# A change to a kernel

A Trainium2 kernel in raw Bass. Each change is traced through the code before it is run; then its result is given, and at the end why.

## The inputs

The reference program's inputs, by name, type and shape:

~~~text
L0_attn_a_x: float32 [2, 1024, 128]
L0_attn_a_wq: float32 [128, 1024]
L0_attn_a_wk: float32 [128, 256]
L0_attn_a_wv: float32 [128, 256]
L0_attn_a_wo: float32 [1024, 128]
L0_attn_b_W_qkv: float32 [128, 3072]
L0_attn_b_W_out: float32 [1024, 128]
L0_ffn_wqkv: float32 [2, 128, 1536]
L0_ffn_q_scale: float32 [2, 64]
L0_ffn_k_scale: float32 [2, 64]
L0_ffn_wo: float32 [2, 512, 128]
L0_ffn_ln_g: float32 [2, 128]
L0_ffn_ln_b: float32 [2, 128]
L0_ffn_w1: float32 [2, 128, 682]
L0_ffn_b1: float32 [2, 682]
L0_ffn_w2: float32 [2, 341, 128]
L0_ffn_b2: float32 [2, 128]
L1_attn_a_w_qkv: float32 [128, 384]
L1_attn_a_b_qkv: float32 [384]
L1_attn_a_w_proj: float32 [128, 128]
L1_attn_a_b_proj: float32 [128]
L1_attn_b_ln1_g: float32 [128]
L1_attn_b_ln1_b: float32 [128]
L1_attn_b_Wqkv: float32 [128, 384]
L1_attn_b_bqkv: float32 [384]
L1_attn_b_Wo: float32 [128, 128]
L1_attn_b_bo: float32 [128]
L1_attn_b_ln2_g: float32 [128]
L1_attn_b_ln2_b: float32 [128]
L1_attn_b_W1: float32 [128, 512]
L1_attn_b_b1: float32 [512]
L1_attn_b_W2: float32 [512, 128]
L1_attn_b_b2: float32 [128]
L1_ffn_gate_w: bfloat16 [32, 128]
L1_ffn_bias: float32 [32]
L1_ffn_W1: bfloat16 [32, 128, 64]
L1_ffn_W3: bfloat16 [32, 128, 64]
L1_ffn_W2: bfloat16 [32, 64, 128]
L1_ffn_sw1: bfloat16 [64, 128]
L1_ffn_sw3: bfloat16 [64, 128]
L1_ffn_sw2: bfloat16 [128, 64]
L2_attn_a_Wq: float32 [128, 128]
L2_attn_a_bq: float32 [128]
L2_attn_a_Wk: float32 [128, 128]
L2_attn_a_bk: float32 [128]
L2_attn_a_Wv: float32 [128, 128]
L2_attn_a_bv: float32 [128]
L2_attn_b_Wq: float32 [128, 128]
L2_attn_b_bq: float32 [128]
L2_attn_b_Wk: float32 [128, 128]
L2_attn_b_bk: float32 [128]
L2_attn_b_Wv: float32 [128, 128]
L2_attn_b_bv: float32 [128]
L2_attn_b_Wo: float32 [128, 128]
L2_attn_b_bo: float32 [128]
L2_ffn_W1: float32 [512, 128]
L2_ffn_b1: float32 [512]
L2_ffn_W2: float32 [128, 512]
L2_ffn_b2: float32 [128]
L2_ffn_scale: float32 []
L3_attn_a_k: float32 [1, 512, 128]
L3_attn_a_v: float32 [1, 512, 128]
L3_attn_a_scale_factor: float32 [1]
L3_attn_a_dropout_p: float32 [1]
L3_attn_b_W_dq: float32 [64, 128]
L3_attn_b_W_uq: float32 [128, 64]
L3_attn_b_W_dkv: float32 [64, 128]
L3_attn_b_W_uk: float32 [128, 64]
L3_attn_b_W_uv: float32 [128, 64]
L3_attn_b_W_o: float32 [128, 128]
L3_ffn_q_node_w: float32 [15, 128]
L3_ffn_q_node_b: float32 [15]
L3_ffn_q_w1: float32 [16, 128, 64]
L3_ffn_q_b1: float32 [16, 64]
L3_ffn_q_w2: float32 [16, 64, 128]
L3_ffn_q_b2: float32 [16, 128]
L3_ffn_k_node_w: float32 [15, 128]
L3_ffn_k_node_b: float32 [15]
L3_ffn_k_w1: float32 [16, 128, 64]
L3_ffn_k_b1: float32 [16, 64]
L3_ffn_k_w2: float32 [16, 64, 128]
L3_ffn_k_b2: float32 [16, 128]
L3_ffn_v_node_w: float32 [15, 128]
L3_ffn_v_node_b: float32 [15]
L3_ffn_v_w1: float32 [16, 128, 64]
L3_ffn_v_b1: float32 [16, 64]
L3_ffn_v_w2: float32 [16, 64, 128]
L3_ffn_v_b2: float32 [16, 128]
~~~

## The kernel

This version passes the check below. Parts that the changes do not touch are left out, as marked.

~~~python
from contextlib import ExitStack, contextmanager
import numpy as np
import concourse.bass as bass
from concourse import mybir
F32 = mybir.dt.float32
BF16 = mybir.dt.bfloat16
ALU = mybir.AluOpType
ACT = mybir.ActivationFunctionType
AX_X = mybir.AxisListType.X
P = 128
S = 1024
NT = S // P
HALF = 512
NH = S // HALF
# ... lines 15 to 18 left out
class Core:
    def __init__(self, nc, ctx, dram):
        self.nc, self.ctx, self.dram = nc, ctx, dram
        self.sems = {}
        def sb(name, shape, dt=F32):
            return ctx.enter_context(nc.sbuf_tensor(name, shape, dt))
        self.sb = sb
        self.X = sb("residual", [P, NT, P])
        self.Y = sb("normalised", [P, NT, P])
        self.H = sb("shifted", [P, NT, P])
        self.XT = sb("x_t", [P, S])
        self.QT, self.KT = sb("q_t", [P, S]), sb("k_t", [P, S])
        self.QB, self.KB = sb("q_t_bf16", [P, S], BF16), sb("k_t_bf16", [P, S], BF16)
# ... lines 32 to 42 stand in the diff
        self.HT = sb("hidden_t", [P, 4, S])
        self.rest = self.HT[:, 0:2, :]
        self.top = self.HT[:, 2, :].bitcast(BF16).rearrange("p (n s) -> p n s", n=2)
# ... lines 46 to 52 stand in the diff
        self.W1E, self.W2E = sb("w_up_eff", [P, 4, P]), sb("w_down_eff", [P, 4, P])
        self.WB = sb("w_bf16", [P, 3, P], BF16)
        self.SEL = sb("pick_rows", [GATE_ROWS, P])
        self.gcols = sb("gain_bias", [P, 4])
        self.gates = sb("gates", [P, NT, GATE_ROWS])
# ... lines 58 to 63 left out
        self.probs = sb("probs_t", [P, 3, HALF])
        self.negmax = sb("neg_max", [P, 2, 4], BF16)
        self.negmax_row = sb("neg_max_row", [P, 2, HALF], BF16)
        self.rden = sb("rden", [P, 4, 1])
        self.odd = sb("odd_scaled", [P, 9])
        self.ident, self.identb = sb("ident", [P, P]), sb("ident_bf16", [P, P], BF16)
        self.masks = sb("masks", [P, 6, P], BF16)
        self.before = sb("before", [P, P])
        self.block1 = sb("block_ones", [P, P])
        self.pick8 = sb("pick8", [P, 8, P])
        self.ones = sb("ones", [P, HALF])
        self.first = sb("first_rows", [P, 3, P], BF16)
        self.rep = sb("replicate", [P, 4, P])
        self.coef = sb("piece_coefs", [P, 4])
        self.rope64 = sb("rope64", [P, 2, S])
        self.rope8 = sb("rope8", [P, 2, S])
        self.xpos = sb("xpos", [P, 4, S])
        self.PS = ctx.enter_context(nc.psum_tensor("psum", [P, 8, HALF], F32))
    def banks(self, first, n=2):
        return self.PS[:, first:first + n, :].rearrange("p b n -> p (b n)")
    def tiles(self, first):
        return self.banks(first).rearrange("p (t d) -> p t d", d=P)
    @contextmanager
    def stage(self, *names):
# ... lines 88 to 96 left out
def one(ap, i):
    v = ap[bass.ds(i, 1)]
    names = "abcd"[:len(v.shape) - 1]
    if len(names) == 1:
        return v
    return v.rearrange(f"z {' '.join(names)} -> (z {names[0]}) {' '.join(names[1:])}")
def load_constants(c):
# ... lines 104 to 117 stand in the diff
            dve.memset(c.negmax_row[:, :, :], 0.0).then_inc(const_set, 1)
            dve.memset(c.carry[0][:, :], 0.0).then_inc(const_set, 1)
            dve.memset(c.carry[1][:, :], 0.0).then_inc(const_set, 1)
            dve.wait_ge(loaded, 16 * (len(todo) + 3))
# ... lines 122 to 128 stand in the diff
        def _(sp):
            sp.dma_start(c.X[:, :, :], one(c.dram["x"], b).rearrange("(t p) d -> p t d", p=P)).then_inc(loaded, 16)
            sp.wait_ge(loaded, 16)
def store_x(c, b):
    with c.stage("x_stored") as (block, stored):
        @block.sync
        def _(sp):
            sp.dma_start(one(c.dram["out"], b).rearrange("(t p) d -> p t d", p=P), c.X[:, :, :]).then_inc(stored, 16)
            sp.wait_ge(stored, 16)
def add_to(c, target, part):
    with c.stage("added") as (block, added):
        @block.vector
        def _(dve):
            dve.tensor_tensor(target[:, :, :], target[:, :, :], part, ALU.add).then_inc(added, 1)
# ... lines 143 to 145 left out
        def _(dve):
            dve.tensor_copy(c.H[:, :, 0:64], src[:, :, 0:64]).then_inc(done, 1)
            dve.memset(c.H[0:1, 0:1, 64:P], 0.0).then_inc(done, 1)
        @block.sync
        def _(sp):
            sp.dma_start(c.H[1:P, :, 64:P], src[0:P - 1, :, 64:P]).then_inc(moved, 16)
            sp.dma_start(c.H[0:1, 1:NT, 64:P], src[P - 1:P, 0:NT - 1, 64:P]).then_inc(moved, 16)
            sp.wait_ge(moved, 32)
def norm_and_turn(c, src, norm=None, gains=None, shift=False):
    with c.stage("ln_loaded", "ln_stats_done", "ln_aggr_done", "ln_root", "ln_rstd_done",
# ... lines 156 to 158 left out
        tiles = c.tiles(0)
        if gains is not None:
            @block.sync
            def _(sp):
                sp.dma_start(c.gcols[:, 0:2], gains).then_inc(loaded, 16)
# ... lines 164 to 180 left out
        def _(pe):
            for t in range(NT):
                if norm is not None:
                    pe.wait_ge(normed, t + 1)
                pe.transpose(tiles[:, t, :], src_t[:, t, :], c.ident[:, :]).then_inc(turned, 1)
        @block.scalar
        def _(act):
# ... lines 188 to 198 left out
            for h in range(NH):
                act.wait_ge(turned, (h + 1) * (NT // NH))
                part = c.XT[:, h * HALF:(h + 1) * HALF]
                if gains is None:
                    act.activation(part, c.banks(0)[:, h * HALF:(h + 1) * HALF], ACT.Copy).then_inc(out_done, 1)
                else:
                    act.activation(part, c.banks(0)[:, h * HALF:(h + 1) * HALF], ACT.Identity,
                                   bias=c.gcols[:, 1:2], scale=c.gcols[:, 0:1]).then_inc(out_done, 1)
class Heads:
    def __init__(self, dim, n, rows, scale, mode, keys=S):
        self.dim, self.n, self.rows, self.scale, self.mode = dim, n, rows, scale, mode
        self.key_tiles = keys // P
    def v(self, c, tile, h):
        w = self.dim + 1
        return c.VA[:, tile, h * w:(h + 1) * w]
    def sees(self, q):
        return {"full": (0, self.key_tiles), "causal": (0, q + 1), "window": (max(q - 1, 0), q + 1)}[self.mode]
    def mask(self, q, k, turned):
        if self.mode == "causal" and q == k:
            return int(turned)
        if self.mode == "window":
            return (2 if q == k else 4) + int(turned)
        return None
def clear_v(c, dim=64):
    with c.stage("ones_set") as (block, ones_set):
        @block.vector
        def _(dve):
            dve.memset(c.VA[:, :, :], 0.0 if dim == 8 else 1.0).then_inc(ones_set, 1)
# ... lines 227 to 232 stand in the diff
    with c.stage("w_loaded", "projected", "rope_one", "rope_two", "rope_sum", "squared", "norm_summed",
                 "norm_root", "norm_clip", "norm_inv", "evacuated", "v_out", "b_loaded") as \
            (block, loaded, projected, one_done, two_done, summed, squared, norm_summed, norm_root,
             norm_clip, norm_inv, evacuated, v_out, b_loaded):
# ... lines 237 to 240 left out
        def v_to(h):
            at = h * (32 if heads.dim == 8 else heads.dim + 1)
# ... lines 243 to 246 left out
        def _(sp):
            sp.dma_start(c.W[:, 0:slots, :], w).then_inc(loaded, 16)
            if bias is not None:
                cols, row = bias
                sp.dma_start(c.bcols[:, 0:slots - 1], cols).then_inc(b_loaded, 16)
                sp.dma_start(c.vbias[:, :], row.partition_broadcast(P)).then_inc(b_loaded, 16)
        @block.tensor
        def _(pe):
            pe.wait_ge(loaded, 16)
            for s in range(slots - 1):
# ... lines 257 to 259 left out
                mm.then_inc(projected, 1)
# ... lines 261 to 271 left out
            tiles = c.tiles(0)
# ... lines 273 to 276 left out
        def _(dve):
            for n, (out, _) in enumerate(outs):
                dve.wait_ge(projected, step * (n + 1))
                straight = c.banks(2 * step * n)
# ... lines 281 to 288 left out
                across = c.banks(2 * step * n + 2)
# ... lines 290 to 345 left out
def attend(c, heads, out_at):
    units = [(h, half) for h in range(heads.n) for half in range(NH)]
    QPH = HALF // P
    pitch = P // heads.n
    work = []
    for u, (h, half) in enumerate(units):
# ... lines 352 to 356 left out
    first = [min(i for i, x in enumerate(work) if x[0] == u) for u in range(len(units))] + [len(work)]
    RING = QPH + 1
    first_index = {32: 0, 64: 1, 128: 2}[pitch]
    with c.stage("rows_ready", "rows_read", "scores_ready", "probs_ready", "pv_done",
# ... lines 361 to 454 left out
        def _(dve):
# ... lines 456 to 469 left out
            def divide(u):
                h, half = units[u]
# ... lines 472 to 497 left out
def project_out(c, target, w, bias=None):
    with c.stage("wo_loaded", "ctx_turned", "ctx_out", "y_ready", "y_added") as \
            (block, loaded, turned, ctx_out, y_ready, y_added):
        @block.sync
        def _(sp):
            sp.dma_start(c.WO[:, :], w).then_inc(loaded, 16)
            if bias is not None:
                sp.dma_start(c.vbias[:, :], bias.partition_broadcast(P)).then_inc(loaded, 16)
        @block.tensor
        def _(pe):
            for t in range(NT):
                pe.transpose(c.tiles(0)[:, t, :], c.CTX[:, t, :], c.ident[:, :]).then_inc(turned, 1)
            pe.wait_ge(loaded, 32 if bias is not None else 16)
            for t in range(NT):
                if t % (NT // NH) == 0:
                    pe.wait_ge(ctx_out, t // (NT // NH) + 1)
                pe.matmul(c.tiles(2)[:, t, :], c.CT[:, t * P:(t + 1) * P], c.WO[:, :],
                          start=True, stop=True).then_inc(y_ready, 1)
        @block.scalar
        def _(act):
            for h in range(NH):
                act.wait_ge(turned, (h + 1) * (NT // NH))
                act.activation(c.CT[:, h * HALF:(h + 1) * HALF], c.PS[:, h, :], ACT.Copy).then_inc(ctx_out, 1)
        @block.vector
        def _(dve):
            if bias is not None:
                dve.wait_ge(loaded, 32)
                dve.tensor_tensor(target[:, :, :], target[:, :, :], c.vbias[:, None, :].to_broadcast([P, NT, P]),
                                  ALU.add).then_inc(y_added, 1)
                dve.wait_ge(y_added, 1)
            for h in range(NH):
# ... lines 529 to 565 stand in the diff
        project(c, one(w, pair), heads, rope=rope, xpos=xpos)
        attend(c, heads, pair_out(c))
        project_out(c, target, one(wo, pair))
def attention8(c, w, bias, mode, rope=None):
    heads = Heads(8, 4, 32, 8.0 ** -0.5, mode)
    clear_v(c, 8)
    with c.nc.Fori(0, 4) as group:
        project(c, one(w, group), heads, bias=None if bias is None else (one(bias[0], group), bias[1][bass.ds(group, 1)].rearrange("z n -> (z n)")),
                rope=rope)
        attend_four(c, heads, group)
def attend_four(c, heads, group):
    QPH = HALF // P
    ROWS, TOP = 96, 100
    items = [(j, side) for j in range(4) for side in range(2)]
    sources = ((c.QT, c.QS), (c.KT, c.KS))
    uses = []
    for u in range(NH):
        for h in range(4):
            for j in range(QPH):
                lo, hi = heads.sees(u * QPH + j)
# ... lines 586 to 589 left out
    work = []
    for u in range(NH):
        for k in range(heads.key_tiles):
            cols = [j for j in range(QPH) if heads.sees(u * QPH + j)[0] <= k < heads.sees(u * QPH + j)[1]]
            if cols:
                work.append((u, k, cols[0], cols[-1] + 1))
    first = [min(i for i, x in enumerate(work) if x[0] == u) for u in range(NH)] + [len(work)]
    with c.stage("replicated", "top_done", "rest_done", "mid_done", "pieces_done", "rows_ready", "rows_read",
# ... lines 598 to 601 left out
        def item_banks(n):
            return 2 * (n % 3)
        @block.tensor
        def _(pe):
            def replicate(n):
                j, side = items[n]
# ... lines 608 to 613 left out
            def row_scores(i):
# ... lines 615 to 789 left out
def mlp(c, target, w1, b1, w2, b2, chunks, gated, batch_weights=False):
# ... lines 791 to 796 left out
        def _(sp):
            if not batch_weights:
                sp.dma_start(W1[:, 0:n_up, :], w1).then_inc(loaded, 16)
                sp.dma_start(W2[:, 0:chunks, :], w2).then_inc(loaded, 16)
            sp.dma_start(c.bcols[:, 0:n_up], b1).then_inc(b_loaded, 16)
            sp.dma_start(c.vbias[:, :], b2.partition_broadcast(P)).then_inc(b_loaded, 16)
# ... lines 803 to 843 left out
def experts(c, i, w, w2, sel, rows, bias=None, cast=False, add_tokens=None, add_turned=None):
# ... lines 845 to 859 left out
            def _(pool):
                pool.wait_ge(loaded, 48)
                pool.tensor_copy(c.W1[:, 0:2, :], c.WB[:, 0:2, :]).then_inc(cast_done, 1)
                pool.tensor_copy(c.W2[:, 0, :], c.WB[:, 2, :]).then_inc(cast_done, 1)
# ... lines 864 to 890 left out
        def _(act):
            for h in range(NH):
                act.wait_ge(up, h + 1)
                act.activation(c.HT[:, 1, h * HALF:(h + 1) * HALF], c.PS[:, 3 * h, :],
                               ACT.Silu if ups == 2 else ACT.Relu).then_inc(acted, 1)
# ... lines 896 to 920 left out
        def _(pe):
            for t in range(NT):
                pe.transpose(c.banks(0)[0:rows, t * P:(t + 1) * P], c.gates[:, t, 0:rows],
                             c.ident[:, :]).then_inc(turned, 1)
        @block.scalar
        def _(act):
            act.wait_ge(turned, NT)
            act.activation(c.gatesT[0:rows, :], c.banks(0)[0:rows, :], ACT.Copy).then_inc(out_done, 1)
# ... lines 929 to 936 left out
        def _(sp):
            sp.dma_start(c.WB[:, 0, 0:EXPERTS], d["moe_gate"]).then_inc(loaded, 16)
            sp.dma_start(c.ebias[:, :], d["moe_bias"].partition_broadcast(P)).then_inc(loaded, 16)
        @block.gpsimd
        def _(pool):
            pool.wait_ge(loaded, 32)
            pool.tensor_copy(c.W1[:, 0, 0:EXPERTS], c.WB[:, 0, 0:EXPERTS]).then_inc(cast_done, 1)
# ... lines 944 to 963 left out
        def _(act):
            act.wait_ge(logits, 1)
            act.activation(score, c.PS[:, 0, 0:NT * EXPERTS].rearrange("p (t e) -> p t e", e=EXPERTS),
                           ACT.Sigmoid).then_inc(sigm, 1)
# ... lines 968 to 1011 left out
        def _(sp):
            sp.dma_start(c.W1[:, 0, 0:LEAVES - 1], node_w).then_inc(loaded, 16)
            sp.dma_start(c.B1[:, 0, 0:LEAVES - 1], node_b).then_inc(loaded, 16)
# ... lines 1015 to 1047 left out
def leaf_bias(c, b2, turned=None, tokens=None):
    with c.stage("b2_loaded", "b2_done", "b2_out") as (block, loaded, done, out_done):
        @block.sync
        def _(sp):
            sp.dma_start(c.SEL[0:LEAVES, :], b2).then_inc(loaded, 16)
# ... lines 1053 to 1065 left out
        def _(act):
            act.wait_ge(done, 1)
            if turned is not None:
                act.activation(turned[:, :], c.banks(0), ACT.Copy).then_inc(out_done, 1)
            else:
                act.activation(tokens, c.tiles(0), ACT.Copy).then_inc(out_done, 1)
def shorten_q_k(c, keys=S):
    with c.stage("short_q", "short_k") as (block, short_q, short_k):
        @block.scalar
        def _(act):
            act.activation(c.QB[:, :], c.QT[:, :], ACT.Copy).then_inc(short_q, 1)
        @block.vector
        def _(dve):
            dve.tensor_copy(c.KB[:, 0:keys], c.KT[:, 0:keys]).then_inc(short_k, 1)
def whole_out(c):
    return lambda h, half: c.CTX[:, 4 * half:4 * half + 4, :]
def local_transformer(c):
    d = c.dram
    norm_and_turn(c, c.X, norm=c.Y)
    for layer in range(2):
        norm_and_turn(c, c.Y, shift=True)
        with c.stage("qk_scales") as (block, loaded):
            @block.sync
# ... lines 1089 to 1095 stand in the diff
    add_to(c, c.X, c.Y[:, :, :])
def mixture(c, n):
    d = c.dram
    norm_and_turn(c, c.X, norm=c.Y)
# ... lines 1100 to 1104 left out
    norm_and_turn(c, c.X, norm=c.Y)
    norm_and_turn(c, c.Y, norm=c.H, gains=d["l1b_ln1"])
    attention8(c, d["l1b_w"], (d["l1b_b"], d["l1b_bv"]), "causal", rope=c.rope8)
    project_out(c, c.Y, d["l1b_wo"], d["l1b_bo"])
    norm_and_turn(c, c.Y, norm=c.H, gains=d["l1b_ln2"])
    mlp(c, c.Y, d["l1b_w1"], d["l1b_b1"], d["l1b_w2"], d["l1b_b2"], 4, False)
    add_to(c, c.X, c.Y[:, :, :])
def adapted_mlp(c):
    d = c.dram
    norm_and_turn(c, c.X, norm=c.Y)
    with c.stage("lora_loaded", "lora_scaled", "lora_rows", "lora_sum") as (block, loaded, scaled, rows, summed):
        @block.sync
        def _(sp):
            sp.dma_start(c.W1[:, 0:4, :], d["l2f_w1"]).then_inc(loaded, 16)
            sp.dma_start(c.W2[:, :, :], d["l2f_w2"]).then_inc(loaded, 16)
            sp.dma_start(c.odd[:, 8:9], d["l2f_scale"].partition_broadcast(P)).then_inc(loaded, 16)
        @block.tensor
        def _(pe):
            for j in range(8):
                pe.matmul(c.tiles(0)[:, j, :], c.pick8[:, j, :], c.Y[:, 0, :], start=True, stop=True).then_inc(rows, 1)
# ... lines 1125 to 1141 left out
    heads = Heads(P, 1, P, P ** -0.5, "causal")
    norm_and_turn(c, c.X, norm=c.Y)
# ... lines 1144 to 1150 left out
    heads = Heads(P, 1, P, 1.0, "full", keys=keys)
    norm_and_turn(c, c.X, norm=c.Y)
# ... lines 1153 to 1155 left out
        def _(sp):
            sp.dma_start(c.W1[:, 0:4, :], d["l3a_k"].rearrange("(t p) d -> p t d", p=P)).then_inc(loaded, 16)
            sp.dma_start(c.VA[:, 0:4, 0:P], d["l3a_v"].rearrange("(t p) d -> p t d", p=P)).then_inc(v_in, 16)
            sp.wait_ge(v_in, 16)
        @block.vector
        def _(dve):
            dve.wait_ge(loaded, 16)
            for t in range(4):
                dve.tensor_scalar(c.W1E[:, t, :], c.W1[:, t, :], c.XT[:, 256 * t:256 * t + 1], None,
                                  ALU.mult).then_inc(k_scaled, 1)
        @block.tensor
        def _(pe):
            for t in range(4):
                pe.wait_ge(k_scaled, t + 1)
                pe.transpose(c.PS[:, 0, t * P:(t + 1) * P], c.W1E[:, t, :], c.ident[:, :]).then_inc(turned, 1)
        @block.scalar
        def _(act):
            act.activation(c.QT[:, :], c.XT[:, :], ACT.Copy).then_inc(k_out, 1)
            act.wait_ge(turned, 4)
            act.activation(c.KT[:, 0:keys], c.PS[:, 0, :], ACT.Copy).then_inc(k_out, 1)
# ... lines 1176 to 1180 left out
    heads = Heads(P, 1, P, P ** -0.5, "full")
    norm_and_turn(c, c.X, norm=c.Y)
    clear_v(c)
    for name, turned in (("q", c.QT), ("k", c.KT), ("v", None)):
# ... lines 1185 to 1193 left out
def latent_attention(c):
    d = c.dram
    norm_and_turn(c, c.X, norm=c.Y)
    with c.stage("lat_loaded", "lat_mm", "lat_out", "lat_zero", "lat_stored") as (block, loaded, mm_done, out_done, zeroed, stored):
# ... lines 1198 to 1203 left out
        def _(sp):
            for dst, src in ((dq, "dq"), (uqT, "uqT"), (dkv, "dkv"), (uk, "uk"), (uv, "uv"), (woT, "woT")):
                sp.dma_start(dst, d[f"l3b_{src}"]).then_inc(loaded, 16)
            sp.wait_ge(out_done, 6)
            sp.dma_start(d["scratch_w"].rearrange("g p s n -> p g s n"), wide).then_inc(stored, 16)
            sp.wait_ge(stored, 16)
# ... lines 1210 to 1221 left out
        def _(dve):
            dve.memset(wide, 0.0).then_inc(zeroed, 1)
            dve.wait_ge(mm_done, 1)
            dve.tensor_copy(aT, c.PS[:, 0, 0:P]).then_inc(out_done, 1)
            dve.wait_ge(mm_done, 2)
            dve.tensor_copy(veT, c.PS[0:64, 1, 0:P]).then_inc(out_done, 1)
            dve.wait_ge(mm_done, 4)
            dve.tensor_copy(keT, c.PS[0:64, 3, 0:P]).then_inc(out_done, 1)
            dve.wait_ge(zeroed, 1)
            dve.wait_ge(mm_done, 6)
            for s, bank in enumerate((2, 4, 5)):
                for g in range(4):
                    ins = dve.tensor_copy(wide[:, g, s, :].rearrange("p (h w) -> p h w", w=32)[:, :, 0:8],
                                          c.PS[:, bank, 32 * g:32 * g + 32].rearrange("p (h e) -> p h e", e=8))
                ins.then_inc(out_done, 1)
    attention8(c, d["scratch_w"], None, "causal")
    add_to(c, c.X, c.CTX[:, :, :])
def network(nc, dram):
    with ExitStack() as ctx:
# ... lines 1241 to 1243 left out
        def gqa():
            norm_and_turn(c, c.X, norm=c.Y)
            attention64(c, c.X, d["l0a_w"], d["l0a_wo"], 8, "causal", 0.125, rope=c.rope64)
        def mha():
            norm_and_turn(c, c.X, norm=c.Y)
            clear_v(c)
# ... lines 1250 to 1263 stand in the diff
            project_out(c, c.X, d["l1a_wo"], d["l1a_bo"])
        def small_causal():
            norm_and_turn(c, c.X, norm=c.Y)
            attention8(c, d["l2b_w"], (d["l2b_b"], d["l2b_bv"]), "causal")
# ... lines 1268 to 1278 left out
def constants():
# ... lines 1280 to 1295 left out
    rep, coef = np.zeros((P, 4, P), f), np.zeros((P, 4), f)
    for a in range(3):
        for b in range(3):
            for n in range(8):
                row = 32 * a + 8 * b + n
                coef[row] = (a >= 1, a == 2, b >= 1, b == 2)
# ... lines 1302 to 1308 stand in the diff
    fr = t[None, :] * frequencies(64)[:, None]
    cos, sin = np.cos(fr), np.sin(fr)
    out["c_rope64"] = np.stack([np.tile(cos, (4, 1)), np.concatenate([-sin, sin] * 2)], 1).astype(f)
    base = ((np.arange(0, 64, 2, dtype=f) + f(0.4 * 64)) / f(1.4 * 64)).astype(f)
    power = ((t - f(S // 2)) / f(32)).astype(f)
    scale = np.power(base[:, None], power[None, :]).astype(f)
    out["c_xpos"] = np.stack([np.tile(cos * scale, (4, 1)), np.concatenate([-sin * scale, sin * scale] * 2),
# ... lines 1316 to 1318 left out
    rope8 = np.zeros((4, 32, 2, S), f)
    rope8[:, 0:8, 0] = np.tile(np.cos(fr8), (2, 1))
    rope8[:, 0:8, 1] = np.concatenate([-np.sin(fr8), np.sin(fr8)])
    out["c_rope8"] = rope8.reshape(P, 2, S)
    for name, rows in (("c_sel34", GATE_ROWS), ("c_sel16", LEAVES)):
# ... lines 1324 to 1328 left out
    return out
def swap_halves(w, dim):
    lead = w.shape[:-1]
    v = w.reshape(*lead, -1, 2, dim // 2)
# ... lines 1333 to 1338 stand in the diff
    for s, w in enumerate(parts):
        out[:, :, s, :, 0:8] = w.reshape(rows, 4, 4, 8).transpose(1, 0, 2, 3)
    return out.reshape(4, rows, len(parts), P)
def by_chunks(w, n):
    return np.ascontiguousarray(w.reshape(n, P, w.shape[-1]).transpose(1, 0, 2))
def layouts(a):
    d = {"x": a["L0_attn_a_x"]}
    def small_biases(name, q_k, v):
        d[name] = by_fours([b.reshape(1, P) for b in q_k])[:, 0].transpose(0, 2, 1)
        d[name + "v"] = by_fours([v.reshape(1, P)])[:, 0, 0]
# ... lines 1349 to 1358 stand in the diff
    for n in range(2):
        w = a["L0_ffn_wqkv"][n]
        q, k, v = w[:, 0:512], w[:, 512:1024], w[:, 1024:]
        stacks["w"].append(by_pairs([q, swap_halves(q, 64), k, swap_halves(k, 64), v], 4))
        stacks["wo"].append(a["L0_ffn_wo"][n].reshape(4, P, P))
        qs, ks = a["L0_ffn_q_scale"][n], a["L0_ffn_k_scale"][n]
        stacks["scales"].append(np.stack([np.tile(s, 2) for s in (qs, swap_halves(qs, 64), ks, swap_halves(ks, 64))], 1))
# ... lines 1366 to 1376 left out
    for name, parts in stacks.items():
# ... lines 1378 to 1438 left out
~~~

## The check

Each version is built for the chip and then run in the instruction-level simulator with its race detector on. The run must end, and the outputs must be finite and agree with the reference within bounds. A version can fail by a data race, a semaphore race, a deadlock, NaN or inf, wrong values, a read of memory that it has not written, or a refusal by the build. The simulator fills memory that was never written with NaN and refuses most reads of bytes that still belong to an earlier tile.

## Change 1, to the kernel above

~~~diff
--- before.py
+++ after.py
@@ -32,11 +32,15 @@
         self.T1, self.T2 = sb("turned", [P, S]), sb("squares", [P, S])
         self.VA = sb("v_and_ones", [P, NT, 136])
         self.QS, self.KS = sb("q_pieces", [P, 4, S], BF16), sb("k_pieces", [P, 4, S], BF16)
+        self.K3 = sb("k_third", [P, 2, S], BF16)
+        self.onehot = sb("onehot", [P, 4])
+        self.coef64 = sb("piece_coefs64", [P, 3])
         self.probs8 = sb("probs8_t", [P, 3, 4, HALF])
         self.rowmax = sb("row_max", [P, 2, 4, 4, 2])
         self.negmax8 = sb("neg_max8", [P, 2, 4, 4], BF16)
         self.out8 = sb("out8_t", [P, 2, HALF])
         self.rden8 = sb("rden8", [P, 2, 4, 4])
+        self.wrows = self.probs8[:, 0, :, :].rearrange("p a (m n) -> p (a m) n", n=P)
         self.vbias = sb("v_bias", [P, P])
         self.bcols = sb("bias_columns", [P, 6])
         self.CTX, self.CT = sb("context", [P, NT, P]), sb("context_t", [P, S])
@@ -46,7 +50,7 @@
         self.mid = self.HT[:, 3, :].bitcast(BF16).rearrange("p (n s) -> p n s", n=2)
         self.stats, self.mv = sb("ln_stats", [P, NT, 6]), sb("ln_mean_var", [P, NT, 2])
         self.rstd = sb("ln_rstd", [P, NT, 2])
-        self.W, self.B = sb("w_qkv", [P, 5, P]), sb("b_qkv", [1, 5, P])
+        self.W = sb("w_qkv", [P, 9, P])
         self.WO, self.BO = sb("w_out", [P, P]), sb("b_out", [1, P])
         self.W1, self.B1 = sb("w_up", [P, 6, P]), sb("b_up", [1, 6, P])
         self.W2, self.B2 = sb("w_down", [P, 4, P]), sb("b_down", [1, P])
@@ -104,14 +108,14 @@
     d = c.dram
     with c.stage("const_loaded", "const_set") as (block, loaded, const_set):
         todo = [(c.ident, d["c_ident"]), (c.before, d["c_before"]), (c.block1, d["c_block1"]),
-                (c.pick8, d["c_pick8"]), (c.rep, d["c_rep"]), (c.coef, d["c_coef"]), (c.rope64, d["c_rope64"]), (c.rope8, d["c_rope8"]), (c.xpos, d["c_xpos"])]
+                (c.pick8, d["c_pick8"]), (c.rep, d["c_rep"]), (c.coef, d["c_coef"]), (c.coef64, d["c_coef64"]), (c.rope64, d["c_rope64"]), (c.rope8, d["c_rope8"]), (c.xpos, d["c_xpos"])]
         @block.sync
         def _(sp):
             for dst, src in todo:
                 sp.dma_start(dst[:], src).then_inc(loaded, 16)
             sp.dma_start(c.H[:, 0:6, :], d["c_masks"]).then_inc(loaded, 16)
             sp.dma_start(c.Y[:, 0:3, :], d["c_first"]).then_inc(loaded, 16)
-            sp.dma_start(c.HT[96:100, :, :], d["c_onehot"]).then_inc(loaded, 16)
+            sp.dma_start(c.onehot[96:100, :], d["c_ident"][0:4, 0:4]).then_inc(loaded, 16)
         @block.vector
         def _(dve):
             dve.memset(c.ones[:, :], 1.0).then_inc(const_set, 1)
@@ -122,7 +126,6 @@
             dve.tensor_copy(c.identb[:, :], c.ident[:, :]).then_inc(const_set, 1)
             dve.tensor_copy(c.masks[:, :, :], c.H[:, 0:6, :]).then_inc(const_set, 1)
             dve.tensor_copy(c.first[:, :, :], c.Y[:, 0:3, :]).then_inc(const_set, 1)
-            dve.tensor_copy(c.KS[96:100, :, :], c.HT[96:100, :, :]).then_inc(const_set, 1)
 def load_x(c, b):
     with c.stage("x_loaded") as (block, loaded):
         @block.sync
@@ -227,6 +230,8 @@
             if dim == 8:
                 dve.wait_ge(ones_set, 1)
                 dve.memset(c.VA[:, :, 8:P:32], 1.0).then_inc(ones_set, 1)
+                dve.tensor_copy(c.KS[96:100, :, :], c.onehot[96:100, :, None].to_broadcast([4, 4, S])
+                                ).then_inc(ones_set, 1)
 def project(c, w, heads, bias=None, rope=None, xpos=None):
     turned = rope is not None or xpos is not None
     slots = 5 if turned else 3
@@ -529,37 +534,313 @@
                 dve.wait_ge(y_ready, (h + 1) * (NT // NH))
                 t = slice(h * (NT // NH), (h + 1) * (NT // NH))
                 dve.tensor_tensor(target[:, t, :], target[:, t, :], c.tiles(2)[:, t, :], ALU.add).then_inc(y_added, 1)
-def project_rows_out(c, pair):
-    per_row = 1024 // 64
-    w = c.HT[:, 0:2, :].rearrange("p a (m n) -> p (a m) n", n=P)
-    by_place = c.CT[:, :].rearrange("p (m r) -> p r m", m=per_row)
-    with c.stage("ctx_turned", "ctx_out", "y_ready", "y_added") as (block, turned, ctx_out, y_ready, y_added):
+def attend_pair(c, pair, w, mode, scale, rope=None, xpos=None, target=None, wo=None):
+    heads = Heads(64, 2, 64, scale, mode)
+    turned = rope is not None or xpos is not None
+    per_item = 2 if turned else 1
+    items = [(h, side) for h in range(2) for side in range(2)]
+    ring = 2 if turned else 4
+    slots = 4 * per_item + 1
+    QPH = HALF // P
+    units = [(half, h) for half in range(NH) for h in range(2)]
+    USES = QPH + 1
+    work = []
+    for u, (half, h) in enumerate(units):
+        for k in range(heads.key_tiles):
+            cols = [j for j in range(QPH) if heads.sees(half * QPH + j)[0] <= k < heads.sees(half * QPH + j)[1]]
+            if cols:
+                work.append((u, k, cols[0], cols[-1] + 1))
+    first = [min(i for i, x in enumerate(work) if x[0] == u) for u in range(len(units))] + [len(work)]
+    rows_mode = target is None
+    pieces = ((c.QS[:, 0:2, :], c.QS[:, 2:4, :]), (c.KS[:, 0:2, :], c.KS[:, 2:4, :], c.K3))
+    PER_ROW = 1024 // 64
+    row_w = c.wrows
+    by_place = c.CT[:, :].rearrange("p (m r) -> p r m", m=PER_ROW)
+    def item_banks(n):
+        return 2 * per_item * (n % ring)
+    v_banks = item_banks(4)
+    with c.stage("w_loaded", "projected", "turn_one", "turn_two", "turn_sum", "top_done", "rest_done", "piece2_done",
+                 "pieces_done", "v_out", "rows_ready", "rows_read", "scores_ready", "probs_ready", "pv_done",
+                 "rden_done", "out_done", "ctx_turned", "ctx_out", "y_ready", "y_added", "wo_loaded",
+                 "nat_ready", "nat_square", "nat_sum", "norm_step", "norm_root", "norm_turned", "norm_rows",
+                 "norm_wide") as \
+            (block, w_loaded, projected, turn_one, turn_two, turn_sum, top_done, rest_done, piece2_done,
+             pieces_done, v_out, rows_ready, rows_read, scores_ready, probs_ready, pv_done,
+             rden_done, out_done, ctx_turned, ctx_out, y_ready, y_added, wo_loaded,
+             nat_ready, nat_square, nat_sum, norm_step, norm_root, norm_turned, norm_rows, norm_wide):
+        @block.sync
+        def _(sp):
+            sp.dma_start(c.W[:, 0:slots, :], one(w, pair)).then_inc(w_loaded, 16)
+            if not rows_mode:
+                sp.dma_start(c.WO[:, :], one(wo, pair)).then_inc(wo_loaded, 16)
         @block.tensor
         def _(pe):
-            for t in range(NT):
-                pe.transpose(c.tiles(0)[:, t, :], c.CTX[:, t, :], c.ident[:, :]).then_inc(turned, 1)
-            pe.wait_ge(ctx_out, NH)
-            for h in range(2):
-                on = slice(64 * h, 64 * h + 64)
-                for m in range(per_row):
-                    mm = pe.matmul(c.PS[on, 2, 0:P], c.CT[on, 64 * m:64 * m + 64], w[on, m, :],
-                                   start=m == 0, stop=m == per_row - 1)
+            def item(n):
+                if n >= ring:
+                    pe.wait_ge(rest_done, n - ring + 1)
+                for s in range(per_item):
+                    for h in range(NH):
+                        mm = pe.matmul(c.PS[:, item_banks(n) + 2 * s + h, :], c.W[:, per_item * n + s, :],
+                                       c.XT[:, h * HALF:(h + 1) * HALF], start=True, stop=True)
+                mm.then_inc(projected, 1)
+            def values():
+                pe.wait_ge(rest_done, 5 - ring)
+                for t in range(NT):
+                    mm = pe.matmul(c.tiles(v_banks)[:, t, :], c.XT[:, t * P:(t + 1) * P], c.W[:, slots - 1, :],
+                                   start=True, stop=True)
+                mm.then_inc(projected, 1)
+            def row_scores(u, j):
+                half, h = units[u]
+                q = half * QPH + j
+                use = u * USES + j
+                lo, hi = heads.sees(q)
+                if use >= 2:
+                    pe.wait_ge(rows_read, use - 1)
+                k = lo
+                while k < hi:
+                    n = 1
+                    masked = heads.mask(q, k, False)
+                    while (masked is None and k + n < hi and (k + n - lo) % QPH and
+                           heads.mask(q, k + n, False) is None):
+                        n += 1
+                    col = (k - lo) % QPH * P
+                    out = c.PS[:, 2 * (use % 2) + (k - lo) // QPH, col:col + n * P]
+                    mm = pe.matmul(out, pieces[0][0][:, h, q * P:(q + 1) * P], pieces[1][0][:, h, k * P:(k + n) * P],
+                                   start=True, stop=masked is None)
+                    if masked is not None:
+                        mm = pe.matmul(out, c.identb[:, :], c.masks[:, masked, :], start=False, stop=True)
+                    k += n
+                mm.then_inc(rows_ready, 1)
+            def max_row(u):
+                use = u * USES + QPH
+                pe.wait_ge(rows_read, use)
+                for j in range(QPH):
+                    mm = pe.matmul(c.PS[0:1, 2 * (use % 2), j * P:(j + 1) * P], c.negmax[:, u % 2, j:j + 1],
+                                   c.identb[:, :], start=True, stop=True)
+                mm.then_inc(rows_ready, 1)
+            def scores(n):
+                u, k, lo, hi = work[n]
+                half, h = units[u]
+                if n >= 2:
+                    pe.wait_ge(probs_ready, n - 1)
+                if n == first[u]:
+                    pe.wait_ge(rows_read, (u + 1) * USES)
+                out = c.PS[:, 4 + n % 2, lo * P:hi * P]
+                q0 = half * HALF
+                for i, (qp, kp) in enumerate(((0, 0), (1, 1), (0, 2))):
+                    pe.matmul(out, pieces[1][kp][:, h, k * P:(k + 1) * P],
+                              pieces[0][qp][:, h, q0 + lo * P:q0 + hi * P], start=i == 0, stop=False)
+                for j in range(lo, hi):
+                    masked = heads.mask(half * QPH + j, k, True)
+                    if masked is not None:
+                        pe.matmul(c.PS[:, 4 + n % 2, j * P:(j + 1) * P], c.identb[:, :], c.masks[:, masked, :],
+                                  start=False, stop=False)
+                mm = pe.matmul(out, c.first[:, 2, :], c.negmax_row[:, u % 2, lo * P:hi * P], start=False, stop=True)
+                mm.then_inc(scores_ready, 1)
+            def weighted(n):
+                u, k, lo, hi = work[n]
+                half, h = units[u]
+                pe.wait_ge(probs_ready, n + 1)
+                if n == first[u] and u >= 1:
+                    pe.wait_ge(out_done, u)
+                for j in range(lo, hi):
+                    mm = pe.matmul(c.PS[:, 6, j * 65:(j + 1) * 65], c.probs[:, n % 3, j * P:(j + 1) * P],
+                                   heads.v(c, k, h), start=n == first[u] and j == lo,
+                                   stop=k + 1 == heads.sees(half * QPH + j)[1], skip_group_check=True)
+                mm.then_inc(pv_done, 1)
+            def turn_context(half):
+                pe.wait_ge(out_done, 2 * (half + 1))
+                if half:
+                    pe.wait_ge(y_added, half)
+                for j in range(QPH):
+                    mm = pe.transpose(c.PS[:, 7, j * P:(j + 1) * P], c.CTX[:, half * QPH + j, :], c.ident[:, :])
+                mm.then_inc(ctx_turned, 1)
+            def project_context(half):
+                pe.wait_ge(ctx_out, half + 1)
+                if rows_mode:
+                    n = 32
+                    for h in range(2):
+                        on = slice(64 * h, 64 * h + 64)
+                        at = 64 * h + n * half
+                        for m in range(PER_ROW):
+                            mm = pe.matmul(c.PS[at:at + n, 7, 0:P], c.CT[on, 64 * m + n * half:64 * m + n * half + n],
+                                           row_w[on, m, :], start=m == 0, stop=m == PER_ROW - 1)
+                        mm.then_inc(y_ready, 1)
+                    return
+                pe.wait_ge(wo_loaded, 16)
+                for j in range(QPH):
+                    t = half * QPH + j
+                    mm = pe.matmul(c.PS[:, 7, j * P:(j + 1) * P], c.CT[:, t * P:(t + 1) * P], c.WO[:, :],
+                                   start=True, stop=True)
                 mm.then_inc(y_ready, 1)
+            pe.wait_ge(w_loaded, 16)
+            for n in range(len(items)):
+                item(n)
+            values()
+            pe.wait_ge(v_out, 1)
+            pe.wait_ge(rest_done, 4)
+            pe.wait_ge(pieces_done, 4)
+            for j in range(QPH):
+                row_scores(0, j)
+            max_row(0)
+            for u in range(len(units)):
+                ahead = list(range(QPH)) if u + 1 < len(units) else []
+                for n in range(first[u], first[u + 1]):
+                    scores(n)
+                    if ahead and ((n - first[u]) % 2 == 1 or first[u + 1] - first[u] < 8):
+                        row_scores(u + 1, ahead.pop(0))
+                    if n > first[u]:
+                        weighted(n - 1)
+                    if u == 2 and n == first[u] + 1:
+                        turn_context(0)
+                    if u == 2 and n == first[u] + 3:
+                        project_context(0)
+                while ahead:
+                    row_scores(u + 1, ahead.pop(0))
+                if u + 1 < len(units):
+                    max_row(u + 1)
+                weighted(first[u + 1] - 1)
+            turn_context(1)
+            project_context(1)
         @block.scalar
         def _(act):
-            rows = S // per_row // NH
-            for h in range(NH):
-                act.wait_ge(turned, (h + 1) * (NT // NH))
-                act.activation(by_place[:, h * rows:(h + 1) * rows, :],
-                               c.PS[:, h, :].rearrange("p (r m) -> p r m", m=per_row), ACT.Copy).then_inc(ctx_out, 1)
+            def source(n):
+                return c.rest[:, n % 2, :] if turned else c.banks(item_banks(n))
+            def top(n):
+                h, side = items[n]
+                act.wait_ge(turn_sum if turned else projected, n + 1)
+                if side == 0:
+                    if n >= 2:
+                        act.wait_ge(rest_done, n - 1)
+                    act.activation(c.top[:, 0, :], source(n), ACT.Copy, scale=c.coef64[:, 0:1]).then_inc(top_done, 1)
+                else:
+                    act.activation(pieces[1][0][:, h, :], source(n), ACT.Copy).then_inc(top_done, 1)
+            def second(n):
+                h, side = items[n]
+                act.wait_ge(rest_done, n + 1)
+                dst = pieces[0][0] if side == 0 else pieces[1][1]
+                act.activation(dst[:, h, :], c.rest[:, n % 2, :], ACT.Copy).then_inc(piece2_done, 1)
+            for n in range(len(items) + 1):
+                if n < len(items):
+                    top(n)
+                if n:
+                    second(n - 1)
+            act.wait_ge(projected, 5)
+            act.activation(c.VA[:, :, 0:130].rearrange("p t (h w) -> p t h w", h=2)[:, :, :, 0:64],
+                           c.tiles(v_banks).rearrange("p t (h w) -> p t h w", h=2), ACT.Copy).then_inc(v_out, 1)
+            def context_out(half):
+                act.wait_ge(ctx_turned, half + 1)
+                if rows_mode:
+                    act.activation(by_place[:, 32 * half:32 * half + 32, :],
+                                   c.PS[:, 7, :].rearrange("p (r m) -> p r m", m=PER_ROW), ACT.Copy).then_inc(ctx_out, 1)
+                else:
+                    act.activation(c.CT[:, half * HALF:(half + 1) * HALF], c.PS[:, 7, :], ACT.Copy).then_inc(ctx_out, 1)
+            for n, (u, k, lo, hi) in enumerate(work):
+                act.wait_ge(scores_ready, n + 1)
+                if n >= 3:
+                    act.wait_ge(pv_done, n - 2)
+                act.activation(c.probs[:, n % 3, lo * P:hi * P], c.PS[:, 4 + n % 2, lo * P:hi * P], ACT.Exp,
+                               scale=scale).then_inc(probs_ready, 1)
+                if u == 2 and n == first[u] + 2:
+                    context_out(0)
+            context_out(1)
         @block.vector
         def _(dve):
-            dve.wait_ge(y_ready, 2)
-            tile = c.X[:, bass.ds(pair, 1), :].rearrange("p z d -> p (z d)")
-            dve.tensor_tensor(tile, tile, c.PS[:, 2, 0:P], ALU.add).then_inc(y_added, 1)
+            def turn(n):
+                x = c.rest[:, n % 2, :]
+                side = items[n][1]
+                straight, across = c.banks(item_banks(n)), c.banks(item_banks(n) + 2)
+                dve.wait_ge(projected, n + 1)
+                if n >= 2:
+                    dve.wait_ge(pieces_done, n - 1)
+                if xpos is None:
+                    dve.tensor_tensor(x, straight, rope[:, 0, :], ALU.mult).then_inc(turn_one, 1)
+                    dve.tensor_tensor(c.T1[:, :], across, rope[:, 1, :], ALU.mult).then_inc(turn_two, 1)
+                dve.wait_ge(turn_one, n + 1)
+                dve.wait_ge(turn_two, n + 1)
+                dve.tensor_tensor(x, x, c.T1[:, :], ALU.add).then_inc(turn_sum, 1)
+            def rest(n):
+                h, side = items[n]
+                x = c.rest[:, n % 2, :]
+                source = x if turned else c.banks(item_banks(n))
+                dve.wait_ge(top_done, n + 1)
+                if n >= 2:
+                    dve.wait_ge(pieces_done, n - 1)
+                if side == 0:
+                    dve.tensor_tensor(x, source, c.top[:, 0, :], ALU.subtract).then_inc(rest_done, 1)
+                else:
+                    dve.scalar_tensor_tensor(x, pieces[1][0][:, h, :], c.coef64[:, 2:3], source,
+                                             ALU.mult, ALU.add).then_inc(rest_done, 1)
+            def third(n):
+                h, side = items[n]
+                x = c.rest[:, n % 2, :]
+                dve.wait_ge(piece2_done, n + 1)
+                if side == 0:
+                    dve.scalar_tensor_tensor(pieces[0][1][:, h, :], pieces[0][0][:, h, :], c.coef64[:, 1:2], x,
+                                             ALU.mult, ALU.add).then_inc(pieces_done, 1)
+                else:
+                    dve.tensor_tensor(pieces[1][2][:, h, :], x, pieces[1][1][:, h, :],
+                                      ALU.subtract).then_inc(pieces_done, 1)
+            for n in range(len(items) + 1):
+                if turned and n < len(items):
+                    turn(n)
+                if n and turned:
+                    third(n - 1)
+                if n < len(items):
+                    rest(n)
+                if n and not turned:
+                    third(n - 1)
+            def maxima(u):
+                half, h = units[u]
+                for j in range(QPH):
+                    use = u * USES + j
+                    lo, hi = heads.sees(half * QPH + j)
+                    dve.wait_ge(rows_ready, use + 1)
+                    dve.tensor_reduce(c.negmax[:, u % 2, j:j + 1], c.banks(2 * (use % 2))[:, 0:(hi - lo) * P],
+                                      AX_X, ALU.max, negate=True).then_inc(rows_read, 1)
+                use = u * USES + QPH
+                dve.wait_ge(rows_ready, use + 1)
+                if u >= 2:
+                    dve.wait_ge(scores_ready, first[u - 1])
+                dve.tensor_copy(c.negmax_row[0:1, u % 2, :], c.PS[0:1, 2 * (use % 2), :]).then_inc(rows_read, 1)
+            def divide(u):
+                half, h = units[u]
+                dve.wait_ge(pv_done, first[u + 1])
+                if u:
+                    dve.wait_ge(out_done, u)
+                o = c.PS[:, 6, 0:QPH * 65].rearrange("p (q w) -> p q w", w=65)
+                dve.reciprocal(c.rden[:, :, :], o[:, :, 64:65]).then_inc(rden_done, 1)
+                dve.wait_ge(rden_done, u + 1)
+                dve.tensor_tensor(c.CTX[:, half * QPH:(half + 1) * QPH, 64 * h:64 * h + 64], o[:, :, 0:64],
+                                  c.rden[:, :, :].to_broadcast([P, QPH, 64]), ALU.mult).then_inc(out_done, 1)
+            def add_out(half):
+                if rows_mode:
+                    dve.wait_ge(y_ready, 2 * (half + 1))
+                    for h in range(2):
+                        at = 64 * h + 32 * half
+                        tile = c.X[at:at + 32, bass.ds(pair, 1), :].rearrange("p z d -> p (z d)")
+                        ins = dve.tensor_tensor(tile, tile, c.PS[at:at + 32, 7, 0:P], ALU.add)
+                    ins.then_inc(y_added, 1)
+                    return
+                dve.wait_ge(y_ready, half + 1)
+                part = target[:, half * QPH:(half + 1) * QPH, :]
+                dve.tensor_tensor(part, part, c.PS[:, 7, :].rearrange("p (t d) -> p t d", d=P), ALU.add
+                                  ).then_inc(y_added, 1)
+            maxima(0)
+            for u in range(len(units)):
+                if u + 1 < len(units):
+                    maxima(u + 1)
+                if u == 2:
+                    add_out(0)
+                divide(u)
+            add_out(1)
+def attention64(c, target, w, wo, n_pairs, mode, scale, rope=None, xpos=None):
+    clear_v(c)
+    with c.nc.Fori(0, n_pairs) as pair:
+        attend_pair(c, pair, w, mode, scale, rope=rope, xpos=xpos, target=target, wo=wo)
 def pair_out(c):
     return lambda h, half: c.CTX[:, 4 * half:4 * half + 4, 64 * h:64 * h + 64]
-def attention64(c, target, w, wo, n_pairs, mode, scale, rope=None, xpos=None):
+def attention64_old(c, target, w, wo, n_pairs, mode, scale, rope=None, xpos=None):
     heads = Heads(64, 2, 64, scale, mode)
     clear_v(c)
     with c.nc.Fori(0, n_pairs) as pair:
@@ -1089,7 +1370,7 @@
             def _(sp):
                 sp.dma_start(c.gcols[:, :], d["l0f_scales"][layer]).then_inc(loaded, 16)
                 sp.wait_ge(loaded, 16)
-        attention64(c, c.Y, d["l0f_w"][layer], d["l0f_wo"][layer], 4, "window", 8.0, xpos=c.xpos)
+        attention64_old(c, c.Y, d["l0f_w"][layer], d["l0f_wo"][layer], 4, "window", 8.0, xpos=c.xpos)
         shift_tokens(c, c.Y)
         norm_and_turn(c, c.H, norm=c.CTX, gains=d["l0f_ln"][layer])
         mlp(c, c.Y, d["l0f_w1"][layer], d["l0f_b1"][layer], d["l0f_w2"][layer], d["l0f_b2"][layer], 3, True)
@@ -1250,14 +1531,10 @@
             with c.stage("wo_loaded") as (block, loaded):
                 @block.sync
                 def _(sp):
-                    w = c.HT[:, 0:2, :].rearrange("p a (m n) -> p (a m) n", n=P)
-                    sp.dma_start(w, d["l0b_wo"]).then_inc(loaded, 16)
+                    sp.dma_start(c.wrows, d["l0b_wo"]).then_inc(loaded, 16)
                     sp.wait_ge(loaded, 16)
-            heads = Heads(64, 2, 64, 0.125, "full")
             with nc.Fori(0, 8) as pair:
-                project(c, one(d["l0b_w"], pair), heads)
-                attend(c, heads, pair_out(c))
-                project_rows_out(c, pair)
+                attend_pair(c, pair, d["l0b_w"], "full", 0.125)
         def small_full():
             norm_and_turn(c, c.X, norm=c.Y)
             attention8(c, d["l1a_w"], (d["l1a_b"], d["l1a_bv"]), "full")
@@ -1302,7 +1579,7 @@
                 for j in range(4):
                     rep[32 * j + n, j, row] = 1
     out["c_rep"], out["c_coef"] = rep, coef
-    out["c_onehot"] = np.ascontiguousarray(np.broadcast_to(np.eye(4, dtype=f)[:, :, None], (4, 4, S)))
+    out["c_coef64"] = np.stack([i >= 64, -(i >= 64).astype(f), -(i < 64).astype(f)], 1).astype(f)
     t = np.arange(S, dtype=f)
     def frequencies(dim):
         return (f(1) / np.power(f(10000), np.arange(0, dim, 2, dtype=f) / f(dim))).astype(f)
@@ -1333,6 +1610,14 @@
     return v[..., ::-1, :].reshape(w.shape)
 def by_pairs(parts, n_pairs):
     return np.ascontiguousarray(np.stack([w.reshape(w.shape[0], n_pairs, P) for w in parts], 2).transpose(1, 0, 2, 3))
+def doubled_pairs(parts, v, n_pairs):
+    out = np.zeros((n_pairs, P, 2 * len(parts) + 1, P), v.dtype)
+    sides = out[:, :, 0:-1].reshape(n_pairs, P, 2, len(parts), 2, 64)
+    for s, w in enumerate(parts):
+        sides[:, :, :, s] = w.reshape(P, n_pairs, 2, 1, 64).transpose(1, 0, 2, 3, 4)
+    out[:, :, 0:-1] = sides.reshape(n_pairs, P, 2 * len(parts), P)
+    out[:, :, -1] = v.reshape(P, n_pairs, P).transpose(1, 0, 2)
+    return out
 def by_fours(parts):
     rows = parts[0].shape[0]
     out = np.zeros((4, rows, len(parts), 4, 32), parts[0].dtype)
@@ -1349,10 +1634,10 @@
     def doubled(w):
         return np.broadcast_to(w.reshape(P, 4, 1, 64), (P, 4, 4, 64)).reshape(P, 1024)
     q, k, v = a["L0_attn_a_wq"], doubled(a["L0_attn_a_wk"]), doubled(a["L0_attn_a_wv"])
-    d["l0a_w"] = by_pairs([q, swap_halves(q, 64), k, swap_halves(k, 64), v], 8)
+    d["l0a_w"] = doubled_pairs([q, swap_halves(q, 64), k, swap_halves(k, 64)], v, 8)
     d["l0a_wo"] = a["L0_attn_a_wo"].reshape(8, P, P)
     w = a["L0_attn_b_W_qkv"]
-    d["l0b_w"] = by_pairs([w[:, 0:1024], w[:, 1024:2048], w[:, 2048:]], 8)
+    d["l0b_w"] = doubled_pairs([w[:, 0:1024], w[:, 1024:2048]], w[:, 2048:], 8)
     d["l0b_wo"] = np.concatenate([a["L0_attn_b_W_out"].reshape(16, 64, P).transpose(1, 0, 2)] * 2)
     stacks = {"w": [], "wo": [], "scales": [], "ln": [], "w1": [], "b1": [], "w2": [], "b2": []}
     hid = a["L0_ffn_w2"].shape[1]
~~~

### Trace

1. Diff, in order.
   - Buffers: adds `K3`, `onehot`, `coef64` and `wrows` (a view of `probs8`). `W` grows to 9 slots and `B` goes.
   - `load_constants`: one more `todo` entry; the one-hot is loaded to a small tile; the KS copy goes.
   - `clear_v`: for dim 8, writes KS rows 96:100.
   - `project_rows_out` is replaced by `attend_pair`, with 30 semaphore names, banks 0 to 7, and buffers QS, KS, K3, rest, top, probs, CTX and CT.
   - `attention64` uses it; the window layers call `attention64_old`; `mha` loads `wrows`.
   - Host: `c_coef64` and `doubled_pairs`.

2. Space and constants. K3 adds 4096 B, onehot and coef64 add 28 B, and W/B goes from 5120 B to 4608 B: net +3612 B. Some allocations are left out; the printed ones come to about 189 KB against about 208 KiB, so no exact total can be formed. The load wait is `16 * (len(todo) + 3)`, with three loads outside `todo` as before. Users of `c.B` or the definition of `i` in `constants` may sit in left-out lines; nothing printed contradicts either edit.

3. Does KS 96:100 hold the one-hot when the 8-wide heads read it? `attend_pair` overwrites all KS rows, but every `attention8` calls `clear_v(c, 8)` first. That copies `onehot[96:100, :, None]` to [4, 4, S], with value 1 where row equals slot, as the old table had. `onehot` is filled from `c_ident[0:4, 0:4]`. Closed.

4. Weights. For L parts, `doubled_pairs` places head h, part s at slot `h*L + s`, with both 64-column halves equal. The turned item n=2h+side reads slot `2*n+s` = 4h+2·side+s, matching q, swapped q, k, swapped k. The unturned case reads slot n. Values are at slot 8 of 9, or 4 of 5. The rope64 rows repeat every 64, which fits two copies of one head.

5. Piece arithmetic, rows below 64 ; rows from 64. Q: top=(0;q1), rest=(q;q−q1), Q0=(q1;q2), Q1=(q1;q3). K: K0=(k1;k1), rest=(k−k1;k), K1=(k2;k1), K2=(k3;k2). The three products (0,0), (1,1), (0,2) give q1k1+q2k1, q1k2+q3k1, q1k3+q2k2: six distinct terms, none repeated. The row maximum uses Q0·K0, enough for a shift that cancels in the division.

6. Projection ring. Turned: banks 0-3 or 4-7; item 2 waits `rest_done` 1, item 3 waits 2, and values (banks 0,1) wait 3, after item 2's turn. Unturned: banks 0, 2, 4, 6; values wait `rest_done` 1, which follows `top_done` 1, so both readers of banks 0,1 have ended. ACT and DVE never read one item's bank together, since `rest` waits `top_done` n+1. Rest slot reuse waits `pieces_done` n-1. `top` reuse at n=2 waits `rest_done` 1. T1 is rewritten only after `top_done` n, which implies `turn_sum` n. The DVE orders turn(1), third(0), rest(1) and turn(2), third(1), rest(2) never wait on a later DVE item.

7. Could row buffers collide? Use 2 waits `rows_read` 1, use 5 waits 4, use 19 (max_row(3)) waits 19. Each `maxima` gives five increments, equal to USES. `negmax_row` for u=2 waits `scores_ready` first[1], so unit 0's readers have ended. Scores of unit u wait `rows_read` 5(u+1), and `scores` n waits `probs_ready` n-1 before reusing bank 4+n%2. `probs` slot n%3 waits `pv_done` n-2. Closed.

8. Accumulation in bank 6. Four regions of 65 columns use only 260 of 512. Only the first matmul of unit u has start; the others find clear bits and overwrite on first touch, which the Trainium skill's PSUM page gives as a working idiom for groups on disjoint columns. The first k covers all four j in causal and full. Unit u waits `out_done` u before clearing.

9. Deadlock around unit 2, causal (first = 0,4,8,16,24). PE: scores(8), scores(9), row(3,0) with use 15 waiting `rows_read` 14, weighted(8) waiting `out_done` 2. DVE supplies it through divide(1), ahead of maxima(3). turn_context(0) follows; ACT, after exp 10, waits `ctx_turned` 1; project_context(0) at n=11 waits `ctx_out` 1. weighted(10) needs exp 10 only. DVE runs maxima(3), add_out(0), divide(2), and weighted(16) waits `out_done` 3. Last: turn_context(1) waits `out_done` 4 and `y_added` 1, both reachable. Full has first = 0,8,16,24,32 with the same relative points. No cycle.

10. Rows output. CT[p, 64m+r] holds token 16r+m; half 1 fills r 32..63. Outputs begin at 0, 64, then 32, 96, 32 partitions each, legal column starts. Head h contracts partitions 64h..64h+63. Could the two row tiles collide in bank 7? They write different 32-partition quadrants, and the Trainium skill's PSUM page reports the measured TensorE row-tile collision for one bank × quadrant, while its quoted guide is stricter and speaks of the whole bank. The removed function also wrote one bank from both row tiles and passed, so this is a small residual risk. `y_ready` counts 2 and 4, matching `2 * (half + 1)`. Only the second add increments `y_added`; the PSUM page states VectorE's queue is strict FIFO, and `latent_attention` likewise marks only the last copy of a run.

11. `wrows` lies in `probs8` slot 0, [P,16,P]; `attend_pair` uses `probs`, so it survives all eight pairs. HT is free for rest and top. VA's ones columns stay, since only columns 0:64 of each 65 are written. `c.first[:, 2, :]` is the pitch-128 entry; its table is left out, and the contraction over 128 rows matches it.

12. Operands: one PSUM tensor input per DVE instruction; PSUM outputs only from PE. `Copy` with a per-partition scale is ordinary activation input per the ScalarE page. The 30 names match the 30 unpacked variables; the stage body is left out, so total semaphore use stays a residual risk.

13. Forecast: no certain fault appears. The riskiest access is bank 7, shared by transposes, the projection and the add; `pe.wait_ge(y_added, half)` with `pe.wait_ge(ctx_out, half + 1)` closes it. Residual risk is in hidden limits. A pass is expected.

Verdict before the run: it passes the check (chance of passing: 79 in 100).

### Result

The version passed the check.

## Why change 1 passed

A near version produced NaN or inf:

~~~text
NonfiniteError: dt.float32@psum_set:[[4096, 128], [1, 1024]]_acted has 3 nonfinite elements, 0.002288818359375%
~~~

From that version to this one:

~~~diff
--- before.py
+++ after.py
@@ -34,4 +34,5 @@
         self.QS, self.KS = sb("q_pieces", [P, 4, S], BF16), sb("k_pieces", [P, 4, S], BF16)
         self.K3 = sb("k_third", [P, 2, S], BF16)
+        self.onehot = sb("onehot", [P, 4])
         self.coef64 = sb("piece_coefs64", [P, 3])
         self.probs8 = sb("probs8_t", [P, 3, 4, HALF])
@@ -115,5 +116,5 @@
             sp.dma_start(c.H[:, 0:6, :], d["c_masks"]).then_inc(loaded, 16)
             sp.dma_start(c.Y[:, 0:3, :], d["c_first"]).then_inc(loaded, 16)
-            sp.dma_start(c.HT[96:100, :, :], d["c_onehot"]).then_inc(loaded, 16)
+            sp.dma_start(c.onehot[96:100, :], d["c_ident"][0:4, 0:4]).then_inc(loaded, 16)
         @block.vector
         def _(dve):
@@ -126,5 +127,4 @@
             dve.tensor_copy(c.masks[:, :, :], c.H[:, 0:6, :]).then_inc(const_set, 1)
             dve.tensor_copy(c.first[:, :, :], c.Y[:, 0:3, :]).then_inc(const_set, 1)
-            dve.tensor_copy(c.KS[96:100, :, :], c.HT[96:100, :, :]).then_inc(const_set, 1)
 def load_x(c, b):
     with c.stage("x_loaded") as (block, loaded):
@@ -231,4 +231,6 @@
                 dve.wait_ge(ones_set, 1)
                 dve.memset(c.VA[:, :, 8:P:32], 1.0).then_inc(ones_set, 1)
+                dve.tensor_copy(c.KS[96:100, :, :], c.onehot[96:100, :, None].to_broadcast([4, 4, S])
+                                ).then_inc(ones_set, 1)
 def project(c, w, heads, bias=None, rope=None, xpos=None):
     turned = rope is not None or xpos is not None
@@ -1579,5 +1581,4 @@
     out["c_rep"], out["c_coef"] = rep, coef
     out["c_coef64"] = np.stack([i >= 64, -(i >= 64).astype(f), -(i < 64).astype(f)], 1).astype(f)
-    out["c_onehot"] = np.ascontiguousarray(np.broadcast_to(np.eye(4, dtype=f)[:, :, None], (4, 4, S)))
     t = np.arange(S, dtype=f)
     def frequencies(dim):
~~~

The easiest place to break was the one-hot table in `c.KS[96:100, :, :]`. The earlier kernel wrote it once, in `load_constants`. Change 1 gives the 64-wide heads `c.KS[:, 0:2, :]` and `c.KS[:, 2:4, :]` as key pieces, and the pieces are written on all 128 partitions. That replaces rows 96 to 99 of all four slots. The 8-wide heads need them again later: `attend_four` keeps `ROWS, TOP = 96, 100`.

The version holds because `clear_v` restores the table for `dim == 8`: `dve.tensor_copy(c.KS[96:100, :, :], c.onehot[96:100, :, None].to_broadcast([4, 4, S])`. `attention8` calls `clear_v(c, 8)` before its loop, and no printed line other than the load writes `c.onehot`.

The near version differs only in this. It still wrote KS from `c.HT[96:100, :, :]` once at the start, so 8-wide heads that ran after a pair found key pieces there. Its message names a [128, 1024] float32 PSUM operand of an activation with 3 nonfinite elements, which is 3 of 131072. Likely these rows multiply the negated maxima, so wrong multipliers shift the exponent by a wrong amount and it overflows. The message names no buffer, and the matmul that reads the rows is left out. The deciding rule comes from the code: a table written once must not share bytes with a buffer that is rewritten while a later stage still needs the table.

The trace in hindsight. Step 3 decided it: it sets the full overwrite of KS by `attend_pair` against the refill in `clear_v(c, 8)`, which is the whole difference from the near version. Step 13 picks bank 7 as the riskiest access, but the neighbouring run failed over KS. The result settles for the simulator what rested on left-out lines: the space total and uses of `c.B` (step 2), the `first` table (step 11) and the semaphore total (step 12). The two row tiles writing different quadrants of bank 7 (step 10) passed the simulator; on the chip that is not run, and the quoted guide there is stricter than the quadrant measurement.

To carry over. When a change lets a new stage write a whole buffer, look for constants kept in a few of its rows since start-up, and check that each later reader's path rewrites them first from a copy nothing else touches.
